# A change to a kernel

A Trainium2 kernel in raw Bass. Each change is traced through the code before it is run; then its result is given, and at the end why.

## The inputs

The reference program's inputs, by name, type and shape:

~~~text
x: float32 [6250, 512]
src: int32 [106250]
dst: int32 [106250]
edge_weight: float32 [106250]
L0_gnn_W_gcn: float32 [512, 128]
L0_gnn_b_gcn: float32 [128]
L0_gnn_W_fc: float32 [512, 128]
L0_gnn_b_fc: float32 [512]
L1_gnn_virt_h: float32 [1, 512]
L1_gnn_virt_edge_index: int32 [2, 1]
L1_gnn_Wq: float32 [512, 512]
L1_gnn_Wk: float32 [512, 512]
L1_gnn_Wv: float32 [512, 512]
L1_gnn_bn_gamma: float32 [512]
L1_gnn_bn_beta: float32 [512]
~~~

## The kernel

This version passes the check below. Parts that the changes do not touch are left out, as marked.

~~~python
import concourse.bass as bass
from concourse import mybir
from contextlib import ExitStack
P = 128
# ... lines 5 to 11 stand in the diff
AX = mybir.AxisListType
LN_EPS, BN_EPS, Z_EPS = 1e-5, 1e-5, 1e-6
CLIP = 5.0
def run_steps(engine, count, ahead, behind, step, ring=RING, peeled=None):
    first = -(-(behind + ring) // ring) if peeled is None else peeled
    last = max(first, (count - 1 - ahead) // ring)
    for s in range(-ahead, ring * first if last > first else count + behind):
        step(s // ring, s % ring)
    if last > first:
        with engine.Fori(first, last) as turn:
            for place in range(ring):
                step(turn, place)
# ... lines 24 to 29 stand in the diff
        self.turn, self.r = turn + (place + by) // ring, (place + by) % ring
        self.fixed = isinstance(self.turn, int)
        self.n = self.turn * ring + self.r
        self.exists = not self.fixed or 0 <= self.n < count
    def wait(self, engine, sem, back=0, per=1):
        if not self.fixed or self.n - back >= 0:
            engine.wait_ge(sem, (self.n + (1 - back)) * per)
    def wait_gathered(self, engine, sems, per=32):
        if not self.fixed or 0 <= self.n:
            engine.wait_ge(sems[self.r], (self.turn + 1) * per)
    def wait_ring(self, engine, sems, per, back=0):
        if not self.fixed or self.turn - back >= 0:
            engine.wait_ge(sems[self.r], (self.turn + (1 - back)) * per)
def build_program(nc, x, src, dst, edge_weight, W_gcn, b_gcn, W_fc, b_fc, Wq, Wk, Wv, gamma, beta, out):
    N, D = x.shape
    E = src.shape[0]
    HID = W_gcn.shape[1]
    HEADS = 8
    DH = D // HEADS
    KT = D // P
    NB = -(-N // P)
    NC = -(-E // CHUNK)
    NG = -(-NC // P)
    NW = 2 * NB
# ... lines 54 to 61 left out
    MODULUS = 1 << NB.bit_length()
# ... lines 63 to 65 left out
    AW = D + HEADS
    HALF = AW // 2
    HD = D // 2
    WT = N - (NW - 1) * WINDOW
# ... lines 70 to 76 left out
    with ctx:
        def sb(name, shape, dt=f32):
            return ctx.enter_context(nc.sbuf_tensor(name, shape, dt))
        def sem(name):
            return ctx.enter_context(nc.semaphore(name))
# ... lines 82 to 86 left out
        x1_dram = dram("x1_rows", (NB * P, D))
        h1_dram = dram("h1_rows", (NB * P, D))
# ... lines 89 to 91 left out
        att = sb("att", [P, NW * HALF])
# ... lines 93 to 102 left out
            def take(self, *shape, dt=f32):
                n = 1
                for s in shape:
                    n *= s
                v = att[:, self.at:self.at + n]
                self.at += n
                assert self.at <= NW * HALF, "tables"
                if dt != f32:
                    v = v.bitcast(dt)
                if len(shape) == 2:
                    v = v.rearrange("p (a b) -> p a b", a=shape[0])
                return v
# ... lines 115 to 139 left out
            def take(self, *shape):
                n = 1
                for s in shape:
                    n *= s
                assert self.at + n <= ARENA, "arena"
                v = arena[:, self.at:self.at + n]
                self.at += n
                if len(shape) == 2:
                    v = v.rearrange("p (a b) -> p a b", a=shape[0])
                if len(shape) == 3:
                    v = v.rearrange("p (a b c) -> p a b c", a=shape[0], b=shape[1])
                return v
# ... lines 152 to 157 stand in the diff
        bias_fc = c.take(D)
# ... lines 159 to 168 left out
        x_in = c.take(D)
        x1 = c.take(D)
        h1 = c.take(D)
        h1T = c.take(D)
# ... lines 173 to 179 left out
        message = message_at.rearrange("p r t (h w) -> p r t h w", h=HEADS)
        product = c.take(2, 2, D)
# ... lines 182 to 195 stand in the diff
            for low, high in ((0, half), (half, count)):
                reach = range(max(0, low - blocks + 1) // P, min(NG - 1, (high - 1) // P) + 1)
# ... lines 198 to 244 left out
        bank = ctx.enter_context(nc.psum_tensor("bank", [P, 8, 512], f32))
# ... lines 246 to 272 left out
        windows_ready = sem("windows_ready")
# ... lines 274 to 284 stand in the diff
                self.stats_done = sem(f"{tag}_stats_done")
# ... lines 286 to 293 left out
                self.projected = sem(f"{tag}_projected")
# ... lines 295 to 298 left out
        projected = sem("projected")
        kv_projected = sem("kv_projected")
        h1_ready = sem("h1_ready")
        h1T_ready = sem("h1T_ready")
        x_back = sem("x_back")
# ... lines 304 to 310 left out
        v_evacuated = sem("v_evacuated")
        kv_stored = sem("kv_stored")
        kv_free = sem("kv_free")
# ... lines 314 to 319 stand in the diff
        index_ready = sem("index_ready")
# ... lines 321 to 338 left out
        message1_ready = sem("message1_ready")
# ... lines 340 to 362 stand in the diff
# ... lines 363 to 371 left out
            if odd:
                engine.dma_start(to[rest:rest + 1, groups, 0:odd],
                                 frm[full * CHUNK:length].rearrange("(p k) -> p k", p=1)).then_inc(edges_in, 16)
            return (groups > 0) + (rest > 0) + (odd > 0)
        loads = []
        def node_rows(t, n):
            if isinstance(n, int):
                return t[n * P:min(N, (n + 1) * P), :] if t is x or t is out else t[n * P:(n + 1) * P, :]
            return t[bass.ds(n * P, P), :]
        def used(t, n, tile):
            if isinstance(n, int) and (t is x or t is out):
                return tile[0:min(P, N - n * P)]
            return tile
        def message_of(it, t, heads):
            to = message[:, it.r % RING, t, 0:heads, :]
# ... lines 387 to 395 left out
        def wait_tile(engine, sem, it, t, back=0):
            if not it.fixed or it.n >= back:
                engine.wait_ge(sem, it.n * 2 + (t + 1 - 2 * back))
        def both(t):
            return t.unsqueeze(1).broadcast_to([P, 2, HD])
# ... lines 401 to 409 stand in the diff
            return engine.value_load(at, min_val=0, max_val=NB - 1)
# ... lines 411 to 414 left out
        def each_counted(engine, it, block_end):
# ... lines 416 to 425 left out
# ... lines 426 to 433 stand in the diff
            return engine.value_load(at, min_val=0, max_val=NW - 1)
        @block.sync
        def _(sp):
# ... lines 437 to 440 left out
            sp.dma_start(w_fc_rows, W_fc.rearrange("(k p) n -> p k n", p=P)).then_inc(weights_in, 16)
            sp.dma_start(b_gcn_col[:, :], b_gcn.rearrange("(p a) -> p a", a=1)).then_inc(weights_in, 16)
            sp.dma_start(bias_fc, b_fc.rearrange("(a n) -> a n", a=1).broadcast_to([P, D])).then_inc(weights_in, 16)
# ... lines 444 to 446 left out
            def step0(turn, place):
# ... lines 448 to 554 stand in the diff
# ... lines 555 to 570 left out
            with pool.If(unsorted > 0):
                pool.dma_start(dst_padded.rearrange("(g p) k -> p g k", p=P), dst_raw).then_inc(dst_stored, 16)
# ... lines 573 to 579 stand in the diff
                    for to, frm in zip(staged, (rank_int, dst_raw, src_raw, w_rows.bitcast(i32))):
# ... lines 581 to 593 stand in the diff
# ... lines 594 to 596 left out
            def gather0(turn, place):
# ... lines 598 to 604 stand in the diff
                        in_offset=bass.IndirectOffsetOnAxis(ap=gather_rows[:, 2 * it.r + t:2 * it.r + t + 1], axis=0),
# ... lines 606 to 612 stand in the diff
                    in_offset=bass.IndirectOffsetOnAxis(ap=gather_rows[:, 2 * it.r + t:2 * it.r + t + 1], axis=0),
                ).then_inc(kv_gathered[it.r], 16)
            def step2(turn, place):
                ahead = Item(turn, place, 3, PAIRS, TURN)
# ... lines 617 to 623 stand in the diff
                if ahead.exists:
                    if ahead.r % RING == 0:
# ... lines 626 to 632 stand in the diff
                    it.wait(pool, weight_ready)
# ... lines 634 to 658 stand in the diff
# ... lines 659 to 667 left out
            if it.exists:
                it.wait(act, s.turned)
                it.wait(act, s.projected, back=2)
# ... lines 671 to 673 left out
        def _(act):
            run_steps(act, NB, 0, 2, lambda turn, place: node_act(act, n0, turn, place))
            act.wait_ge(tables_ready, 1)
# ... lines 677 to 687 stand in the diff
                nc.scalar.activation(h1T, bank[:, 4, :], ACT.Copy).then_inc(h1T_ready, 1)
            def edges0(turn, place):
# ... lines 690 to 696 stand in the diff
                def block_end(blocks):
# ... lines 698 to 718 stand in the diff
                if it.exists:
# ... lines 720 to 725 left out
                if it.exists and it.r % RING == 0:
# ... lines 727 to 733 stand in the diff
                it = Item(turn, place, 0, PAIRS, TURN)
                if it.exists:
                    it.wait(act, clipped)
                    it.wait(act, att_summed, back=RING, per=2)
                    nc.scalar.activation(message[:, it.r % RING, :, :, DH], score[:, it.r % 2, :, :], ACT.Exp,
                                         scale=DH ** -0.5).then_inc(weight_ready, 1)
# ... lines 740 to 746 left out
            def squares(turn, place):
# ... lines 748 to 754 stand in the diff
            run_steps(act, NB, 0, 0, squares)
            act.wait_ge(bn_var_ready, 1)
            nc.scalar.activation(scale_b, scale_b, ACT.Sqrt).then_inc(bn_std_ready, 1)
        def rank_edges(dve):
# ... lines 759 to 763 left out
            with dve.Fori(0, NG * P) as row:
                dve.wait_ge(row_in, row * 16 + 16)
# ... lines 766 to 795 left out
        def _(dve):
# ... lines 797 to 879 left out
            dve.wait_ge(fcT_in_psum, 1)
            nc.vector.tensor_copy(w_fcT, bank[:, 0, :]).then_inc(fcT_ready, 1)
            def node_stats(s, turn, place):
                it = Item(turn, place, 0, NB)
                if it.exists:
                    it.wait_ring(dve, s.x_in, 16)
# ... lines 886 to 892 stand in the diff
                                            ALU.add).then_inc(s.var_ready, 1)
                it = Item(turn, place, -1, NB)
                if it.exists:
# ... lines 896 to 898 left out
                    nc.vector.scalar_tensor_tensor(shift[:, it.r:it.r + 1], mean_var[:, it.r, 0:1], -1.0,
                                                   scale[:, it.r:it.r + 1], ALU.mult, ALU.mult).then_inc(s.norm_ready, 1)
# ... lines 901 to 926 left out
            nc.vector.memset(att[:, 0:NW * HALF - 6 * NS], 0.0).then_inc(windows_ready, 1)
            for r in range(RING):
# ... lines 929 to 948 stand in the diff
                dve.wait_ge(x1_std_ready, blocks)
                nc.vector.reciprocal(scale[:, 0:1], scale[:, 0:1]).then_inc(x1_scale_ready, 1)
# ... lines 951 to 959 stand in the diff
                it = Item(turn, place, 2, FP, LP)
                if it.exists:
                    it.wait(dve, summed, back=LP)
                    for t in range(2):
                        last = nc.vector.tensor_scalar(onehot_w[:, 2 * it.r + t, :], column[:, :],
                                                       pair_scalar(dst_in_block, it, t), pair_scalar(weight_of, it, t),
# ... lines 966 to 980 stand in the diff
                ended = Item(turn, place, -3, PAIRS, TURN)
                def add_tile(t):
# ... lines 983 to 985 left out
                    to = att[:, bass.ds(window * HALF, HALF)]
                    nc.vector.scalar_tensor_tensor(to, to, pair_scalar(same_window, ended, t), bank[:, 4 + t, 0:HALF],
                                                   ALU.mult, ALU.add).then_inc(att_added, 1)
# ... lines 989 to 1005 left out
                if it.exists:
                    it.wait(dve, product_ready)
                    nc.vector.tensor_reduce(score[:, it.r % 2, :, :].rearrange("p t h -> p (t h)"),
                                            product[:, it.r % 2, :, :].rearrange("p t (h d) -> p (t h) d", h=HEADS),
                                            AX.X, ALU.add).then_inc(score_ready, 1)
# ... lines 1011 to 1017 left out
            flat_z = recip_z.rearrange("p b h -> p (b h)")
            def row(it):
                return att[:, it.n * AW:it.n * AW + D] if it.fixed else att[:, bass.ds(it.n * AW, D)]
# ... lines 1021 to 1038 stand in the diff
            link(nc.vector.tensor_scalar(mean_b, mean_b, 1.0 / N, None, ALU.mult))
            def center(turn, place):
                it = Item(turn, place, 0, NB)
                nc.vector.tensor_tensor(row2(it), row2(it), both(mean_b), ALU.subtract).then_inc(centered, 1)
# ... lines 1043 to 1045 left out
            link(nc.vector.tensor_tensor(scale_b, scale_b, bank[:, 1, HD:D], ALU.add))
# ... lines 1047 to 1061 stand in the diff
                for k in range(KT):
# ... lines 1063 to 1089 left out
            def step0(turn, place):
# ... lines 1091 to 1096 left out
                if it.exists:
# ... lines 1098 to 1102 left out
                    last.then_inc(n0.projected, 1)
# ... lines 1104 to 1109 left out
            for g in range(NG):
                nc.tensor.matmul(bank[:, 6, 0:NW - 1], ones[:, :], passed[:, g, :], start=(g == 0), stop=(g == NG - 1))
            select_rows(window_halves, (dst_rows, src_rows), window_selects_ready).then_inc(windows_in_psum, 1)
# ... lines 1113 to 1136 stand in the diff
                    it.wait_ring(pe, xg_gathered, 32)
# ... lines 1138 to 1142 left out
                    last.then_inc(summed, 1)
# ... lines 1144 to 1163 stand in the diff
                nc.tensor.matmul(bank[:, place, 0:P], zeros[0:1, :], zeros[0:1, :], start=True, stop=False)
# ... lines 1165 to 1176 stand in the diff
                if it.exists:
                    windows = [slot_window(pe, it, t) for t in range(2)]
# ... lines 1179 to 1185 stand in the diff
                    last.then_inc(queries_ready, 1)
                it = Item(turn, place, 3, PAIRS, TURN)
# ... lines 1188 to 1194 stand in the diff
                    last.then_inc(onehot_turned, 1)
# ... lines 1196 to 1208 left out
            def row(it):
                return att[:, it.n * AW:it.n * AW + D] if it.fixed else att[:, bass.ds(it.n * AW, D)]
            def sum_nodes(to, it, frm):
                if it.fixed and it.n == NB - 1:
                    nc.tensor.matmul(to[:, 0:HD], block_ones[:, :], frm[:, 0:HD], start=False, stop=False)
                    return nc.tensor.matmul(to[:, HD:D], tail_ones[:, :], frm[:, HD:D], start=False, stop=True)
# ... lines 1215 to 1221 stand in the diff
            run_steps(pe, NB, 0, 0, sum_rows, ROWS)
            def sum_squares(turn, place):
# ... lines 1224 to 1226 left out
                last.then_inc(var_summed if it.fixed and it.n == NB - 1 else square_read, 1)
# ... lines 1228 to 1246 left out
~~~

## The check

Each version is built for the chip and then run in the instruction-level simulator with its race detector on. The run must end, and the outputs must be finite and agree with the reference within bounds. A version can fail by a data race, a semaphore race, a deadlock, NaN or inf, wrong values, a read of memory that it has not written, or a refusal by the build. The simulator fills memory that was never written with NaN and refuses most reads of bytes that still belong to an earlier tile.

## Change 1, to the kernel above

~~~diff
--- before.py
+++ after.py
@@ -5,7 +5,7 @@
 CHUNK = P
 WINDOW = P // 2
 RING = 4
-LONG = 16
+LONG = 24
 f32, i32 = mybir.dt.float32, mybir.dt.int32
 ALU = mybir.AluOpType
 ACT = mybir.ActivationFunctionType
@@ -24,6 +24,8 @@
         for s in range(ring * last, count + behind):
             step(s // ring, s % ring)
 ROWS = 8
+XROWS = 16
+XAHEAD = 13
 GROUP = 4
 class Item:
     def __init__(self, turn, place, by, count, ring=RING):
@@ -152,6 +154,7 @@
         w_gcn = sb("w_gcn", [P, KT, HID])
         b_gcn_col = sb("b_gcn_col", [P, 1])
         w_fc_rows = sb("w_fc_rows", [P, KT, HID])[:, :, :]
+        beta_b = w_fc_rows.rearrange("p k n -> p (k n)")
         c = Carver()
         w_qkv = c.take(KT, 3 * D)
         w_fcT = c.take(D)
@@ -182,14 +185,13 @@
         score = c.take(2, 2, HEADS)
         q_ring = c.take(QR * D)
         c = Carver()
-        x1_in = c.take(ROWS, D)
+        x1_in = c.take(XROWS, D)
         h1_in = c.take(ROWS, D)
         square = c.take(RING, D)
         recip_z = c.take(NB, HEADS)
         mean_b = c.take(HD)
         scale_b = c.take(HD)
         gamma_b = c.take(HD)
-        beta_b = c.take(HD)
         def halves(count, blocks):
             half = -(-count // 2)
             found = []
@@ -274,11 +276,7 @@
         fcT_in_psum = sem("fcT_in_psum")
         fcT_ready = sem("fcT_ready")
         w_qkv_in = sem("w_qkv_in")
-        act_go = sem("act_go")
-        pool_go = sem("pool_go")
-        pe_go = sem("pe_go")
-        sp_go = sem("sp_go")
-        vec_go = sem("vec_go")
+        go = sem("go")
         class NodeSems:
             def __init__(self, tag):
                 self.x_in = [sem(f"{tag}_x_in{r}") for r in range(RING)]
@@ -314,6 +312,8 @@
         hidden_ready = sem("hidden_ready")
         fc_done = sem("fc_done")
         x1_ready = sem("x1_ready")
+        beta_in = sem("beta_in")
+        x1_with_beta = sem("x1_with_beta")
         q_evacuated = sem("q_evacuated")
         k_evacuated = sem("k_evacuated")
         rows_stored = sem("rows_stored")
@@ -340,23 +340,20 @@
         att_summed = sem("att_summed")
         att_added = sem("att_added")
         norm_in = sem("norm_in")
-        z_ready = sem("z_ready")
         h1_back = [sem(f"h1_back{r}") for r in range(ROWS)]
-        x1_back = [sem(f"x1_back{r}") for r in range(ROWS)]
+        x1_back = [sem(f"x1_back{r}") for r in range(XROWS)]
         attended = sem("attended")
-        with_h = [sem(f"with_h{n}") for n in ("_even", "_odd")]
+        with_h = sem("with_h")
         mean_summed = sem("mean_summed")
-        mean_ready = sem("mean_ready")
         centered = sem("centered")
         squared = sem("squared")
         square_read = sem("square_read")
         var_summed = sem("var_summed")
         bn_var_ready = sem("bn_var_ready")
         bn_std_ready = sem("bn_std_ready")
-        x1_biased = sem("x1_biased")
         scaled = sem("scaled")
         y_ready = sem("y_ready")
-        y_stored = [sem(f"y_stored{r}") for r in range(ROWS)]
+        y_stored = [sem(f"y_stored{r}") for r in range(RING)]
         block = ctx.enter_context(nc.Block())
         def load_chunks(engine, to, frm, length):
             full = length // CHUNK
@@ -401,9 +398,6 @@
         def halves_of(t, n):
             rows = t[n * P:(n + 1) * P, :] if isinstance(n, int) else t[bass.ds(n * P, P), :]
             return rows.rearrange("(s d) (w f) -> s d w f", s=2, w=2)
-        def wait_with_h(engine, it, back=0):
-            if not it.fixed or it.n >= back:
-                engine.wait_ge(with_h[it.r % 2], it.turn * (ROWS // 2) + (it.r // 2 + 1 - back // 2))
         def slot_block(engine, it, t):
             at = it.n * 2 + t
             at = block_of[0:1, at:at + 1] if it.fixed else block_of[0:1, bass.ds(at, 1)]
@@ -426,8 +420,6 @@
             with engine.If(ends > 0):
                 block_end(engine.snap(ends // COUNTS))
                 rest(1)
-        def before_last(blocks, back=1):
-            return nc.s_assert_within((blocks + (MODULUS - back)) % MODULUS, 1, NB - 1)
         def slot_window(engine, it, t):
             at = it.n * 2 + t
             at = window_of[0:1, at:at + 1] if it.fixed else window_of[0:1, bass.ds(at, 1)]
@@ -448,107 +440,118 @@
                 it = Item(turn, place, 3, NB)
                 if it.exists:
                     it.wait(sp, n0.h_ready, back=RING)
-                    sp.sem_inc(sp_go, 1)
+                    sp.sem_inc(go, 1)
                     sp.dma_start(used(x, it.n, xt[:, it.r, :]), node_rows(x, it.n)).then_inc(n0.x_in[it.r], 16)
                 it = Item(turn, place, -5, NB)
                 if it.exists:
                     it.wait(sp, n0.evacuated)
-                    sp.sem_inc(sp_go, 1)
+                    sp.sem_inc(go, 1)
                     sp.dma_start(node_rows(xg_dram, it.n), xg_out[:, it.r, :]).then_inc(n0.stored[it.r], 16)
             run_steps(sp, NB, 3, 5, step0)
             for r in range(RING):
                 sp.wait_ge(n0.stored[r], 16 * len(range(r, NB, RING)))
             sp.sem_inc(kv_free, 1)
+            sp.sem_inc(rows_stored, 64)
+            sp.wait_ge(fcT_in_psum, 1)
+            sp.dma_start(beta_b, beta.rearrange("(a n) -> a n", a=1).broadcast_to([P, D])).then_inc(beta_in, 16)
             def step1(turn, place):
-                it = Item(turn, place, 1, NB)
-                if it.exists:
-                    it.wait(sp, x1_ready, back=1)
-                    sp.sem_inc(sp_go, 1)
-                    sp.dma_start(used(x, it.n, x_in), node_rows(x, it.n)).then_inc(x_back, 16)
                 it = Item(turn, place, 0, NB)
                 if it.exists:
-                    it.wait(sp, h1_ready)
-                    sp.sem_inc(sp_go, 1)
+                    it.wait(sp, x1_with_beta)
+                    sp.sem_inc(go, 1)
+                    it.wait(sp, h1_ready, back=-1)
+                    sp.sem_inc(go, 1)
                     for w in range(2):
                         nodes = slice(w * WINDOW, (w + 1) * WINDOW)
-                        for to, frm in ((x1_dram, x1), (h1_dram, h1)):
+                        for to, frm in ((x1_dram, x_in), (h1_dram, h1)):
                             sp.dma_start(halves_of(to, it.n)[:, :, w, :].rearrange("s d f -> d s f"),
                                          frm[nodes].rearrange("d (s f) -> d s f", s=2)).then_inc(rows_stored, 16)
+                it = Item(turn, place, 1, NB)
+                if it.exists:
+                    it.wait(sp, rows_stored, per=64)
+                    sp.sem_inc(go, 1)
+                    sp.dma_start(used(x, it.n, x_in), node_rows(x, it.n)).then_inc(x_back, 16)
                 it = Item(turn, place, -1, NB)
-                if it.exists:
-                    it.wait(sp, v_evacuated)
-                    sp.sem_inc(sp_go, 1)
-                    it.wait(sp, k_evacuated)
-                    sp.sem_inc(sp_go, 1)
+                if it.fixed and it.n < 0:
+                    sp.wait_ge(v_evacuated, it.n + 3)
+                    sp.wait_ge(k_evacuated, it.n + 3)
+                    sp.wait_ge(q_evacuated, it.n + 3)
+                    sp.sem_inc(kv_free, 1)
+                elif it.exists:
+                    it.wait(sp, v_evacuated, back=-2)
+                    sp.sem_inc(go, 1)
+                    it.wait(sp, k_evacuated, back=-2)
+                    sp.sem_inc(go, 1)
                     sp.dma_start(node_rows(kv_dram, it.n), kv_out).then_inc(kv_stored, 16)
-                    it.wait(sp, q_evacuated)
-                    sp.sem_inc(sp_go, 1)
+                    it.wait(sp, q_evacuated, back=-2)
+                    sp.sem_inc(go, 1)
                     sp.dma_start(node_rows(q_dram, it.n), q_out).then_inc(kv_stored, 16)
                     it.wait(sp, kv_stored, per=32)
                     sp.sem_inc(kv_free, 1)
             run_steps(sp, NB, 1, 1, step1)
-            sp.wait_ge(rows_stored, 64 * NB)
-            sp.wait_ge(q_evacuated, NB)
-            sp.wait_ge(h1T_ready, NB)
+            sp.wait_ge(rows_stored, 64 * NB + 64)
+            sp.wait_ge(q_evacuated, NB + 2)
+            sp.wait_ge(h1T_ready, NB + 1)
             for w in range(QR):
                 sp.dma_start(q_ring[0:WINDOW, w * D:(w + 1) * D],
                              q_dram[w * WINDOW:(w + 1) * WINDOW, :]).then_inc(q_loaded, 16)
                 sp.wait_ge(q_loaded, 16 * (w + 1))
-                sp.sem_inc(sp_go, 1)
+                sp.sem_inc(go, 1)
             with sp.Fori(1, NW // QR) as turn:
                 for place in range(QR):
                     slots = sp.value_load(slots_through[0:1, bass.ds(turn * QR + (place - QR), 1)], min_val=1, max_val=TS)
                     sp.wait_ge(queries_ready, (slots + 1) // 2)
-                    sp.sem_inc(sp_go, 1)
+                    sp.sem_inc(go, 1)
                     sp.dma_start(q_ring[0:WINDOW, place * D:(place + 1) * D],
                                  q_dram[bass.ds((turn * QR + place) * WINDOW, WINDOW), :]).then_inc(q_loaded, 16)
                     sp.wait_ge(q_loaded, turn * (16 * QR) + 16 * (place + 1))
-                    sp.sem_inc(sp_go, 1)
+                    sp.sem_inc(go, 1)
             for w in range(NW // QR * QR, NW):
                 slots = sp.value_load(slots_through[0:1, w - QR:w - QR + 1], min_val=1, max_val=TS)
                 sp.wait_ge(queries_ready, (slots + 1) // 2)
-                sp.sem_inc(sp_go, 1)
+                sp.sem_inc(go, 1)
                 place = w % QR
                 sp.dma_start(q_ring[0:WINDOW, place * D:(place + 1) * D],
                              q_dram[w * WINDOW:(w + 1) * WINDOW, :]).then_inc(q_loaded, 16)
                 sp.wait_ge(q_loaded, 16 * (w + 1))
-                sp.sem_inc(sp_go, 1)
+                sp.sem_inc(go, 1)
             sp.wait_ge(att_added, TS)
-            for to, frm in ((gamma_b, gamma), (beta_b, beta)):
-                for half in range(2):
-                    sp.dma_start(to[half * WINDOW:(half + 1) * WINDOW, :],
-                                 frm[half * HD:(half + 1) * HD].rearrange("(a n) -> a n", a=1).broadcast_to([WINDOW, HD])
-                                 ).then_inc(norm_in, 16)
+            for half in range(2):
+                sp.dma_start(gamma_b[half * WINDOW:(half + 1) * WINDOW, :],
+                             gamma[half * HD:(half + 1) * HD].rearrange("(a n) -> a n", a=1).broadcast_to([WINDOW, HD])
+                             ).then_inc(norm_in, 16)
             def step_h(turn, place):
                 it = Item(turn, place, 6, NB, ROWS)
                 if it.exists:
-                    wait_with_h(sp, it, back=ROWS)
-                    sp.sem_inc(sp_go, 1)
+                    it.wait(sp, with_h, back=ROWS)
+                    sp.sem_inc(go, 1)
                     sp.dma_start(h1_in[:, it.r, :], node_rows(h1_dram, it.n)).then_inc(h1_back[it.r], 16)
             run_steps(sp, NB, 6, 0, step_h, ROWS)
             def step_y(turn, place):
-                it = Item(turn, place, 5, NB, ROWS)
-                if it.exists:
-                    it.wait_ring(sp, y_stored, 32, back=1)
-                    sp.sem_inc(sp_go, 1)
+                it = Item(turn, place, XAHEAD, NB, XROWS)
+                if it.exists:
+                    old = Item(turn, place, XAHEAD - XROWS, NB, RING * 4)
+                    if not old.fixed or old.n >= 0:
+                        sp.wait_ge(y_stored[old.r % RING], old.turn * 128 + (old.r // RING + 1) * 32)
+                    sp.sem_inc(go, 1)
                     sp.dma_start(x1_in[:, it.r, :], node_rows(x1_dram, it.n)).then_inc(x1_back[it.r], 16)
-                it = Item(turn, place, 0, NB, ROWS)
+                it = Item(turn, place, 0, NB, XROWS)
                 if it.exists:
                     it.wait(sp, y_ready)
-                    sp.sem_inc(sp_go, 1)
+                    sp.sem_inc(go, 1)
                     for half in range(2):
                         cols = slice(half * HD, (half + 1) * HD)
                         frm = x1_in[half * WINDOW:(half + 1) * WINDOW, it.r, :].rearrange("d (w f) -> d w f", w=2)
                         if it.fixed and it.n == NB - 1:
                             low = it.n * P
-                            sp.dma_start(out[low:low + WINDOW, cols], frm[:, 0, :]).then_inc(y_stored[it.r], 16)
-                            sp.dma_start(out[low + WINDOW:N, cols], frm[0:WT, 1, :]).then_inc(y_stored[it.r], 16)
+                            sp.dma_start(out[low:low + WINDOW, cols], frm[:, 0, :]).then_inc(y_stored[it.r % RING], 16)
+                            sp.dma_start(out[low + WINDOW:N, cols], frm[0:WT, 1, :]).then_inc(y_stored[it.r % RING], 16)
                         else:
                             rows = out[it.n * P:(it.n + 1) * P, cols] if it.fixed else out[bass.ds(it.n * P, P), cols]
-                            sp.dma_start(rows.rearrange("(w d) f -> d w f", w=2), frm).then_inc(y_stored[it.r], 16)
-            run_steps(sp, NB, 5, 0, step_y, ROWS)
-            for r in range(ROWS):
-                sp.wait_ge(y_stored[r], 32 * len(range(r, NB, ROWS)) + (32 if (NB - 1) % ROWS == r else 0))
+                            sp.dma_start(rows.rearrange("(w d) f -> d w f", w=2), frm).then_inc(y_stored[it.r % RING], 16)
+            run_steps(sp, NB, XAHEAD, 0, step_y, XROWS)
+            for r in range(RING):
+                sp.wait_ge(y_stored[r], 32 * len(range(r, NB, RING)) + (32 if (NB - 1) % RING == r else 0))
         @block.gpsimd
         def _(pool):
             nc.gpsimd.memset(dst_raw, NONE).then_inc(padded, 1)
@@ -573,7 +576,7 @@
                 pool.wait_ge(dst_stored, 16)
                 with pool.Fori(0, NG * P) as row:
                     pool.wait_ge(row_read, row + 1)
-                    pool.sem_inc(pool_go, 1)
+                    pool.sem_inc(go, 1)
                     pool.dma_start(row_raw, dst_padded[bass.ds(row, 1), :].broadcast_to([P, CHUNK])).then_inc(row_in, 16)
                 pool.wait_ge(ranked, 1)
                 with pool.Fori(0, NG * CHUNK) as col:
@@ -581,13 +584,13 @@
                         last = nc.gpsimd.tensor_copy(to, frm.rearrange("p g k -> p (g k)")[:, bass.ds(col, 1)])
                     last.then_inc(column_staged, 1)
                     pool.wait_ge(column_staged, col + 1)
-                    pool.sem_inc(pool_go, 1)
+                    pool.sem_inc(go, 1)
                     for to, frm, out_sem in zip(ordered, staged[1:], column_out):
                         pool.indirect_dma_start(out=to, out_offset=bass.IndirectOffsetOnAxis(ap=staged[0], axis=0),
                                                 in_=frm, in_offset=None).then_inc(out_sem, 16)
                     for out_sem in column_out:
                         pool.wait_ge(out_sem, col * 16 + 16)
-                        pool.sem_inc(pool_go, 1)
+                        pool.sem_inc(go, 1)
                 for to, frm in zip((dst_raw, src_raw, w_rows.bitcast(i32)), ordered):
                     pool.dma_start(to, frm.rearrange("(g p k) a -> p g (k a)", g=NG, p=P)).then_inc(reordered, 16)
                 pool.wait_ge(reordered, 48)
@@ -598,7 +601,7 @@
                 it = Item(turn, place, 0, FP, LP)
                 it.wait(pool, index_ready)
                 it.wait(pool, summed, back=LP)
-                pool.sem_inc(pool_go, 1)
+                pool.sem_inc(go, 1)
                 for t in range(2):
                     pool.indirect_dma_start(
                         out=xg_in[:, 2 * it.r + t, :], out_offset=None, in_=xg_dram,
@@ -606,7 +609,7 @@
                     ).then_inc(xg_gathered[it.r], 16)
             run_steps(pool, FP, 0, 0, gather0, LP, peeled=1)
             pool.wait_ge(kv_stored, 32 * NB)
-            pool.wait_ge(rows_stored, 64 * NB)
+            pool.wait_ge(rows_stored, 64 * NB + 64)
             def gather_kv(it, t):
                 pool.indirect_dma_start(
                     out=kv_in[:, it.r % RING, t, :], out_offset=None, in_=kv_dram,
@@ -617,7 +620,7 @@
                 it = Item(turn, place, 0, PAIRS, TURN)
                 if it.exists:
                     it.wait(pool, score_ready)
-                    pool.sem_inc(pool_go, 1)
+                    pool.sem_inc(go, 1)
                     flat = score[:, it.r % 2, :, :]
                     limit = CLIP * DH ** 0.5
                     nc.gpsimd.tensor_scalar(flat, flat, limit, -limit, ALU.min, ALU.max).then_inc(clipped, 1)
@@ -626,7 +629,7 @@
                         pool.wait_ge(index2_ready, ahead.turn * (TURN // RING) + (ahead.r // RING + 1))
                     ahead.wait(pool, message1_ready, back=RING)
                     ahead.wait(pool, message0_ready, back=RING)
-                    pool.sem_inc(pool_go, 1)
+                    pool.sem_inc(go, 1)
                     gather_kv(ahead, 0)
                     gather_kv(ahead, 1)
                 if it.exists:
@@ -634,25 +637,6 @@
                     it.wait(pool, att_summed, back=RING, per=2)
                     nc.gpsimd.tensor_tensor(*message_of(it, 0, POOL_HEADS), ALU.mult).then_inc(message0_ready, 1)
             run_steps(pool, PAIRS, 3, 0, step2, TURN)
-            def attend_odd(turn, place):
-                it = Item(turn, place, 0, NB, ROWS)
-                if it.r % 2 == 1:
-                    it.wait_ring(pool, h1_back, 16)
-                    pool.sem_inc(pool_go, 1)
-                    it.wait(pool, attended)
-                    pool.sem_inc(pool_go, 1)
-                    to = att[:, it.n * AW:it.n * AW + D] if it.fixed else att[:, bass.ds(it.n * AW, D)]
-                    nc.gpsimd.tensor_tensor(to, square[:, it.r % RING, :], h1_in[:, it.r, :],
-                                            ALU.add).then_inc(with_h[1], 1)
-            run_steps(pool, NB, 0, 0, attend_odd, ROWS)
-            pool.wait_ge(norm_in, 64)
-            def bias2(turn, place):
-                it = Item(turn, place, 2, NB, ROWS)
-                if it.exists:
-                    it.wait_ring(pool, x1_back, 16)
-                    to = x1_in[:, it.r, :].rearrange("p (w f) -> p w f", w=2)
-                    nc.gpsimd.tensor_tensor(to, to, both(beta_b), ALU.add).then_inc(x1_biased, 1)
-            run_steps(pool, NB, 2, 0, bias2, ROWS)
         def node_act(act, s, turn, place):
             it = Item(turn, place, 0, NB)
             if it.exists:
@@ -677,11 +661,11 @@
             act.wait_ge(weights_in, 64)
             def attention_rows(count):
                 act.wait_ge(kv_projected, count)
-                act.sem_inc(act_go, 1)
+                act.sem_inc(go, 1)
                 act.wait_ge(kv_free, count)
                 nc.scalar.activation(kv_out[:, 0:D], bank[:, 5, :], ACT.Copy).then_inc(k_evacuated, 1)
                 act.wait_ge(projected, count)
-                act.sem_inc(act_go, 1)
+                act.sem_inc(go, 1)
                 nc.scalar.activation(q_out, bank[:, 7, :], ACT.Copy).then_inc(q_evacuated, 1)
             def turned_rows(count):
                 act.wait_ge(turned, count)
@@ -690,7 +674,7 @@
                 it = Item(turn, place, LP, FP, LP)
                 if it.exists:
                     it.wait_ring(act, xg_gathered, 32, back=1)
-                    act.sem_inc(act_go, 1)
+                    act.sem_inc(go, 1)
                     nc.scalar.activation(gather_rows[:, 2 * it.r:2 * it.r + 2], pair_columns(first_rows, it),
                                          ACT.Copy).then_inc(index_ready, 1)
                 it = Item(turn, place, -1, FP, LP)
@@ -698,21 +682,19 @@
                     act.wait_ge(closed, blocks)
                     nc.scalar.activation(hidden, wide[:, bass.ds(sum_bank(blocks), P)], ACT.Identity,
                                          bias=b_gcn_col[:, :]).then_inc(hidden_ready, 1)
-                    with act.If(blocks > 1):
-                        turned_rows(before_last(blocks))
-                    with act.If(blocks > 2):
-                        attention_rows(before_last(blocks, 2))
+                    turned_rows(blocks)
+                    attention_rows(blocks)
                     act.wait_ge(x1_var_ready, blocks)
                     nc.scalar.activation(scale[:, 0:1], spread[:, 0:1], ACT.Sqrt).then_inc(x1_std_ready, 1)
                     act.wait_ge(x1_norm_ready, blocks)
                     nc.scalar.activation(h1, x1, ACT.Relu, bias=shift[:, 0:1], scale=scale[:, 0:1]).then_inc(h1_ready, 1)
                 each_counted(act, it, block_end)
             run_steps(act, FP, LP, 1, edges0, LP, peeled=1)
-            attention_rows(NB - 1)
-            turned_rows(NB)
-            attention_rows(NB)
+            attention_rows(NB + 1)
+            turned_rows(NB + 1)
+            attention_rows(NB + 2)
             act.wait_ge(kv_stored, 32 * NB)
-            act.wait_ge(rows_stored, 64 * NB)
+            act.wait_ge(rows_stored, 64 * NB + 64)
             scaled_heads = [(0, h) for h in range(POOL_HEADS, HEADS)] + [(1, h) for h in range(HEADS)]
             def step2(turn, place):
                 it = Item(turn, place, 2, PAIRS, TURN)
@@ -727,7 +709,7 @@
                     count = min(RING, PAIRS - it.n) if it.fixed else RING
                     for i in range(-TURN, -RING):
                         Item(turn, place, RING + i, PAIRS, TURN).wait_gathered(act, kv_gathered)
-                    act.sem_inc(act_go, 1)
+                    act.sem_inc(go, 1)
                     frm = rows_of[:, it.n * 2:it.n * 2 + 2 * count] if it.fixed else rows_of[:, bass.ds(it.n * 2, 2 * count)]
                     nc.scalar.activation(gather_rows[:, 2 * it.r:2 * it.r + 2 * count], frm,
                                          ACT.Copy).then_inc(index2_ready, 1)
@@ -748,7 +730,7 @@
                 it = Item(turn, place, 0, NB)
                 it.wait(act, centered)
                 it.wait(act, square_read, back=RING)
-                act.sem_inc(act_go, 1)
+                act.sem_inc(go, 1)
                 at = it.n * AW
                 nc.scalar.activation(square[:, it.r, :], att[:, at:at + D] if it.fixed else att[:, bass.ds(at, D)],
                                      ACT.Square).then_inc(squared, 1)
@@ -886,7 +868,7 @@
                     it.wait(dve, s.h_ready, back=RING)
                     nc.vector.bn_stats(stats[:, it.r, :], xt[:, it.r, :]).then_inc(s.stats_done, 1)
                     it.wait(dve, s.stats_done)
-                    dve.sem_inc(vec_go, 1)
+                    dve.sem_inc(go, 1)
                     nc.vector.bn_aggr(mean_var[:, it.r, :], stats[:, it.r, :]).then_inc(s.aggr_done, 1)
                     it.wait(dve, s.aggr_done)
                     nc.vector.tensor_scalar(spread[:, it.r:it.r + 1], mean_var[:, it.r, 1:2], LN_EPS, None,
@@ -929,20 +911,22 @@
                 dve.wait_ge(n0.stored[r], 16 * len(range(r, NB, RING)))
             nc.vector.memset(zeros, 0.0).then_inc(zeros_ready, 1)
             dve.wait_ge(weights_in, 64)
+            dve.wait_ge(beta_in, 16)
+            nc.vector.memset(h1T, 0.0)
+            nc.vector.memset(h1, 0.0).then_inc(h1_ready, 1)
             def first_residual(blocks):
                 dve.wait_ge(x_back, blocks * 16)
                 nc.vector.tensor_tensor(x_in, x_in, bias_fc, ALU.add).then_inc(x_with_bias, 1)
-                with dve.If(blocks > 1):
-                    dve.wait_ge(rows_stored, before_last(blocks) * 64)
-                    dve.sem_inc(vec_go, 1)
+                dve.wait_ge(rows_stored, blocks * 64)
+                dve.sem_inc(go, 1)
                 dve.wait_ge(x_with_bias, blocks)
-                dve.sem_inc(vec_go, 1)
+                dve.sem_inc(go, 1)
                 dve.wait_ge(fc_done, blocks)
                 nc.vector.tensor_tensor(x1, x_in, bank[:, 4, :], ALU.add).then_inc(x1_ready, 1)
                 dve.wait_ge(x1_ready, blocks)
                 nc.vector.bn_stats(stats[:, 0, :], x1).then_inc(x1_stats, 1)
                 dve.wait_ge(x1_stats, blocks)
-                dve.sem_inc(vec_go, 1)
+                dve.sem_inc(go, 1)
                 nc.vector.bn_aggr(mean_var[:, 0, :], stats[:, 0, :]).then_inc(x1_aggr, 1)
                 dve.wait_ge(x1_aggr, blocks)
                 nc.vector.tensor_scalar(spread[:, 0:1], mean_var[:, 0, 1:2], LN_EPS, None, ALU.add).then_inc(x1_var_ready, 1)
@@ -951,9 +935,10 @@
                 dve.wait_ge(x1_scale_ready, blocks)
                 nc.vector.scalar_tensor_tensor(shift[:, 0:1], mean_var[:, 0, 0:1], -1.0, scale[:, 0:1],
                                                ALU.mult, ALU.mult).then_inc(x1_norm_ready, 1)
+                nc.vector.tensor_tensor(x_in, x1, beta_b, ALU.add).then_inc(x1_with_beta, 1)
             def values_out(count):
                 dve.wait_ge(kv_free, count)
-                dve.sem_inc(vec_go, 1)
+                dve.sem_inc(go, 1)
                 dve.wait_ge(kv_projected, count)
                 nc.vector.tensor_copy(kv_out[:, D:2 * D], bank[:, 6, :]).then_inc(v_evacuated, 1)
             def edges0(turn, place):
@@ -966,15 +951,14 @@
                                                        ALU.is_equal, ALU.mult)
                     last.then_inc(onehot_w_ready, 1)
                 def block_end(blocks):
-                    with dve.If(blocks > 2):
-                        values_out(before_last(blocks, 2))
+                    values_out(blocks)
                     first_residual(blocks)
                 each_counted(dve, Item(turn, place, -1, FP, LP), block_end)
             run_steps(dve, FP, 2, 1, edges0, LP, peeled=1)
-            values_out(NB - 1)
-            values_out(NB)
+            values_out(NB + 1)
+            values_out(NB + 2)
             dve.wait_ge(kv_stored, 32 * NB)
-            dve.wait_ge(rows_stored, 64 * NB)
+            dve.wait_ge(rows_stored, 64 * NB + 64)
             nc.vector.memset(onehotT[WINDOW:P, :, :, :], 0.0)
             nc.vector.memset(q_ring[WINDOW:P, :], 0.0).then_inc(rows_cleared, 1)
             def step2(turn, place):
@@ -1021,18 +1005,20 @@
             def row2(it):
                 return row(it).rearrange("p (w f) -> p w f", w=2)
             def attend(turn, place):
+                it = Item(turn, place, 1, NB, ROWS)
+                if it.exists:
+                    v = att[:, it.n * AW:(it.n + 1) * AW] if it.fixed else att[:, bass.ds(it.n * AW, AW)]
+                    v = v.rearrange("p (h w) -> p h w", h=HEADS)[:, :, 0:DH]
+                    rz = flat_z[:, it.n * HEADS:(it.n + 1) * HEADS] if it.fixed else flat_z[:, bass.ds(it.n * HEADS, HEADS)]
+                    it.wait(dve, with_h, back=RING)
+                    nc.vector.tensor_tensor(square[:, it.r % RING, :].rearrange("p (h d) -> p h d", h=HEADS), v,
+                                            rz.unsqueeze(2).broadcast_to([P, HEADS, DH]), ALU.mult).then_inc(attended, 1)
                 it = Item(turn, place, 0, NB, ROWS)
-                v = att[:, it.n * AW:(it.n + 1) * AW] if it.fixed else att[:, bass.ds(it.n * AW, AW)]
-                v = v.rearrange("p (h w) -> p h w", h=HEADS)[:, :, 0:DH]
-                part = square[:, it.r % RING, :]
-                rz = flat_z[:, it.n * HEADS:(it.n + 1) * HEADS] if it.fixed else flat_z[:, bass.ds(it.n * HEADS, HEADS)]
-                wait_with_h(dve, it, back=RING)
-                nc.vector.tensor_tensor(part.rearrange("p (h d) -> p h d", h=HEADS), v, rz.unsqueeze(2).broadcast_to([P, HEADS, DH]), ALU.mult).then_inc(attended, 1)
-                if it.r % 2 == 0:
+                if it.exists:
                     it.wait_ring(dve, h1_back, 16)
                     it.wait(dve, attended)
-                    nc.vector.tensor_tensor(row(it), part, h1_in[:, it.r, :], ALU.add).then_inc(with_h[0], 1)
-            run_steps(dve, NB, 0, 0, attend, ROWS)
+                    nc.vector.tensor_tensor(row(it), square[:, it.r % RING, :], h1_in[:, it.r, :], ALU.add).then_inc(with_h, 1)
+            run_steps(dve, NB, 1, 0, attend, ROWS)
             dve.wait_ge(mean_summed, 1)
             link(nc.vector.tensor_copy(mean_b, bank[:, 0, 0:HD]))
             link(nc.vector.tensor_tensor(mean_b, mean_b, bank[:, 0, HD:D], ALU.add))
@@ -1047,15 +1033,18 @@
             nc.vector.tensor_scalar(scale_b, scale_b, 1.0 / N, BN_EPS, ALU.mult, ALU.add).then_inc(bn_var_ready, 1)
             dve.wait_ge(bn_std_ready, 1)
             link(nc.vector.reciprocal(scale_b, scale_b))
-            dve.wait_ge(norm_in, 64)
+            dve.wait_ge(norm_in, 32)
             link(nc.vector.tensor_tensor(scale_b, scale_b, gamma_b, ALU.mult))
             def finish(turn, place):
-                it = Item(turn, place, 0, NB, ROWS)
-                nc.vector.tensor_tensor(row2(it), row2(it), both(scale_b), ALU.mult).then_inc(scaled, 1)
-                it.wait(dve, scaled)
-                it.wait(dve, x1_biased)
-                nc.vector.tensor_tensor(x1_in[:, it.r, :], row(it), x1_in[:, it.r, :], ALU.add).then_inc(y_ready, 1)
-            run_steps(dve, NB, 0, 0, finish, ROWS)
+                it = Item(turn, place, 1, NB, XROWS)
+                if it.exists:
+                    nc.vector.tensor_tensor(row2(it), row2(it), both(scale_b), ALU.mult).then_inc(scaled, 1)
+                it = Item(turn, place, 0, NB, XROWS)
+                if it.exists:
+                    it.wait(dve, scaled)
+                    it.wait_ring(dve, x1_back, 16)
+                    nc.vector.tensor_tensor(x1_in[:, it.r, :], row(it), x1_in[:, it.r, :], ALU.add).then_inc(y_ready, 1)
+            run_steps(dve, NB, 1, 0, finish, XROWS)
         @block.tensor
         def _(pe):
             def turn_rows(s, it, to):
@@ -1113,24 +1102,29 @@
             pe.wait_ge(windows_ready, 1)
             def banks_free(count):
                 pe.wait_ge(q_evacuated, count)
-                pe.sem_inc(pe_go, 1)
+                pe.sem_inc(go, 1)
                 pe.wait_ge(k_evacuated, count)
-                pe.sem_inc(pe_go, 1)
+                pe.sem_inc(go, 1)
                 pe.wait_ge(v_evacuated, count)
-                pe.sem_inc(pe_go, 1)
+                pe.sem_inc(go, 1)
             def turn_h1(count):
                 pe.wait_ge(h1_ready, count)
                 for k in range(KT):
                     last = nc.tensor.transpose(bank[:, 4, k * P:(k + 1) * P], h1[:, k * P:(k + 1) * P], ident[:, :])
                 last.then_inc(turned, 1)
-            def project(count):
-                pe.wait_ge(h1T_ready, count)
+            def products():
                 for i, done in ((1, None), (2, kv_projected), (0, projected)):
                     for k in range(KT):
                         last = nc.tensor.matmul(bank[:, 4 + i if i else 7, :], h1T[:, k * P:(k + 1) * P],
                                                 w_qkv[:, k, i * D:(i + 1) * D], start=(k == 0), stop=(k == KT - 1))
                     if done is not None:
                         last.then_inc(done, 1)
+            def project(count):
+                pe.wait_ge(h1T_ready, count)
+                products()
+            pe.wait_ge(h1_ready, 1)
+            pe.sem_inc(go, 1)
+            products()
             def edges0(turn, place):
                 it = Item(turn, place, 0, FP, LP)
                 if it.exists:
@@ -1144,20 +1138,16 @@
                 def block_end(blocks):
                     nc.tensor.matmul(wide[:, bass.ds(sum_bank(blocks), P)], zeros[0:1, :], zeros[0:1, :], start=False,
                                      stop=True).then_inc(closed, 1)
-                    with pe.If(blocks > 1):
-                        turn_h1(before_last(blocks))
+                    turn_h1(blocks)
                     pe.wait_ge(hidden_ready, blocks)
-                    pe.sem_inc(pe_go, 1)
+                    pe.sem_inc(go, 1)
                     nc.tensor.matmul(wide[:, bass.ds(sum_bank(blocks), P)], zeros[0:1, :], zeros[0:1, :], start=True,
                                      stop=False)
-                    with pe.If(blocks > 1):
-                        pe.wait_ge(h1T_ready, before_last(blocks))
-                        pe.sem_inc(pe_go, 1)
+                    pe.wait_ge(h1T_ready, blocks)
+                    pe.sem_inc(go, 1)
                     nc.tensor.matmul(bank[:, 4, :], hidden, w_fcT, start=True, stop=True).then_inc(fc_done, 1)
-                    with pe.If(blocks > 1):
-                        with pe.If(blocks > 2):
-                            banks_free(before_last(blocks, 2))
-                        project(before_last(blocks))
+                    banks_free(blocks)
+                    project(blocks)
                 each_counted(pe, it, block_end)
             pe.wait_ge(zeros_ready, 1)
             for place in range(GROUP):
@@ -1165,12 +1155,10 @@
             run_steps(pe, FP, 0, 0, edges0, LP, peeled=1)
             for place in range(GROUP):
                 nc.tensor.matmul(bank[:, place, 0:P], zeros[0:1, :], zeros[0:1, :], start=False, stop=True)
-            turn_h1(NB)
-            banks_free(NB - 1)
-            project(NB)
-            pe.wait_ge(q_evacuated, NB)
-            pe.wait_ge(k_evacuated, NB)
-            pe.wait_ge(v_evacuated, NB)
+            turn_h1(NB + 1)
+            banks_free(NB + 1)
+            project(NB + 1)
+            banks_free(NB + 2)
             pe.wait_ge(rows_cleared, 1)
             def step2(turn, place):
                 it = Item(turn, place, 1, PAIRS, TURN)
@@ -1179,7 +1167,7 @@
                     it.wait(pe, onehotT_ready)
                     it.wait(pe, product_ready, back=2)
                     pe.wait_ge(q_loaded, windows[1] * 16 + 16)
-                    pe.sem_inc(pe_go, 1)
+                    pe.sem_inc(go, 1)
                     for t in range(2):
                         last = nc.tensor.matmul(bank[:, 2 * (it.r % 2) + t, :], onehotT[:, it.r % 2, t, :],
                                                 q_ring[:, bass.ds(windows[t] % QR * D, D)], start=True, stop=True)
@@ -1188,7 +1176,7 @@
                 if it.exists:
                     it.wait(pe, onehot_ready)
                     it.wait(pe, onehotT_ready, back=2)
-                    pe.sem_inc(pe_go, 1)
+                    pe.sem_inc(go, 1)
                     for t in range(2):
                         last = nc.tensor.transpose(bank[0:WINDOW, 6 + it.r % 2, t * P:(t + 1) * P], onehot[:, it.r, t, :],
                                                    ident[:, :])
@@ -1215,7 +1203,7 @@
                 return nc.tensor.matmul(to, block_ones[:, :], frm, start=(it.fixed and it.n == 0), stop=False)
             def sum_rows(turn, place):
                 it = Item(turn, place, 0, NB, ROWS)
-                wait_with_h(pe, it)
+                it.wait(pe, with_h)
                 last = sum_nodes(bank[:, 0, :], it, row(it))
                 if it.fixed and it.n == NB - 1:
                     last.then_inc(mean_summed, 1)
~~~

### Trace

1. Hunks, in order.
 - `LONG` 16→24; new `XROWS = 16`, `XAHEAD = 13`.
 - `beta_b` becomes a view of `w_fc_rows`; `x1_in` grows from 8 to 16 rows.
 - Five `*_go` semaphores become `go`. `beta_in` and `x1_with_beta` are new; `with_h` is single; `y_stored` has 4, `x1_back` 16; `z_ready`, `mean_ready`, `x1_biased` leave.
 - `before_last` and `wait_with_h` leave.
 - SP: seed `rows_stored` with 64, load beta, reordered `step1`, new `step_h`/`step_y` waits.
 - Pool loses `attend_odd` and `bias2`. ACT, DVE and PE lose the `If` guards and gain one dummy h1 and one dummy projection; final counts become NB+1 and NB+2.
 - DVE: `attend` and `finish` run one item ahead.

2. Does `go` race? Every printed use is `sem_inc(go, 1)` and none is a wait, so no wait can be met by the wrong engine's increment.

3. Who writes `beta_b` before `x_in, x1, beta_b`? SP waits `fcT_in_psum` ≥ 1, so the transposes of `w_fc_rows` are done, then loads it; DVE waits `beta_in` ≥ 16. The view is KT*HID wide; `w_fcT` and `hidden` imply HID = P, so it is D wide. DVE itself waits `fcT_in_psum` before the node phase, so SP is not stuck there.

4. The dummy round. DVE clears `h1T`, then `h1` with `h1_ready` = 1. Vector is a strict FIFO by the Trainium skill's TensorE page, and PE waits for the second memset. PE's `products()` writes banks 5, 6, 7: earlier readers? DVE has waited for every `n0.stored`, which SP issues only after `evacuated`, and the DVE readers of bank 6 precede the memset in its queue. `kv_projected` = `projected` = 1. The wait on `w_qkv_in` is in left-out lines; no printed line decides it.

5. Block 1 by hand. PE: `closed` 1, `turn_h1(1)` on the zero h1, `turned` 1. ACT: hidden, `turned_rows(1)` gives `h1T_ready` 1, `attention_rows(1)` needs `kv_projected` 1 and `kv_free` 1 (SP's first increment), giving k and q evacuated 1. DVE: `values_out(1)` gives v 1. PE: fc into bank 4 after `h1T_ready` 1, `banks_free(1)` passes, `project(1)` gives `kv_projected` 2. DVE: `x_back` 16, `rows_stored` ≥ 64 from the seed, x1, then `x1_norm_ready`, then `x_in` = x1 + beta. ACT: `h1_ready` 2. Nothing waits backwards.

6. SP `step1`. At s=-1: the load of x 0 waits `rows_stored` 64 (seed); item -2 waits evacuations 1, and `kv_free` becomes 2. At s=0: `x1_with_beta` 1, `h1_ready` 2, stores (total 128), load of x 1 at 128, item -1 waits evacuations 2, `kv_free` 3. At s=1: stores (192), load of x 2, item 0 waits evacuations 3 and stores kv 0, `kv_free` 4. Is node 0 really evacuation 3? Real h1 number 1 is turned by `turn_h1(2)`, projected by `project(2)` as `kv_projected` 3, evacuated by count 3: yes. `attention_rows(4)` needs `kv_free` 4, which comes after `kv_stored` 32, so `kv_out` is free.

7. Middle block b: `kv_free` b needs SP s=b-3, whose waits are `x1_with_beta` b-2, `h1_ready` b-1, evacuations b-1, all from earlier blocks. The x load for b comes at s=b-2 and needs `h1_ready` b, from block b-1. No cycle. Last: node NB-1 needs evacuation NB+2; `project(NB+1)` gives `kv_projected` NB+2 and `kv_free` NB+2 follows node NB-2. SP's and PE's final waits agree with these totals.

8. Overwrites. x1 at b+1: DVE waits `rows_stored` 64(b+1), which needs SP past `h1_ready` b+1, so ACT has read x1 and `h1` is stored. `h1` at b is also read by `turn_h1(b)`; ACT has waited `turned` b. `x_in` is rewritten after `x1_ready` was waited for; reloaded only after its stores finished. Tail rows of the last tile keep the previous tile's finite values. `h1T` is rewritten after `turned`, which follows the preceding projection in PE order. Bank 4: fc waits `h1T_ready` b; the next transpose waits `h1_ready` b+1, after DVE's read.

9. The seed on a DMA semaphore. The Trainium skill's DMA page advises a dedicated semaphore that is 0 at first DMA use; here it is 64. Each wait still asks for an exact full total with one block of four stores in flight, and DVE passes 64 before `x1_with_beta` 1 can allow a store. The counts are sound; whether a checker dislikes the seed is not shown.

10. `attend`: s=-1 makes square 0; s=0 makes square 1, then waits `attended` 1 and `h1_back[0]` 16 and writes row 0. Square n waits `with_h` ≥ n-3, so n-4 is finished. Row n ends at n*AW+D, and the read for n+1 begins at (n+1)*AW. SP reloads `h1_in` after `with_h` ≥ n-7, for the same slot of 8. PE waits n+1 on the single counter. NB-1 closes without an extra item.

11. `step_y`: load n=s+13 replaces n-16=s-3. At s=3: `old` n=0, `y_stored[0]` ≥ 32; nodes 0 only are issued in that class, since 4 is later. Dynamic turn 1, place 0: `old.turn` 0, r 13, `y_stored[1]` ≥ 128, nodes 1, 5, 9, 13: exact. The next of that class, 17, is unissued. Final waits add 32 for the class of NB-1, whose halves are stored by two DMAs each.

12. `finish`: scale of n+1 is issued, then `scaled` ≥ n+1, `x1_back` full, add. beta was added in row layout before the halves were split, so each feature keeps its beta. `norm_in` gets two DMAs, 32, and the wait is 32. Phase-3 buffers first load after `att_added` TS, so the enlarged `x1_in` lies over idle bytes.

13. `LONG` = 24 divides by RING and by 2. Its users, the `ARENA` size and the semaphore total stand in left-out lines; no total can be formed.

14. Ranking: no certain fault is found. The riskiest new access is DVE's write of `x_in` with x1 + beta against SP's store and reload; it is closed by `it.wait(sp, x1_with_beta)` and `it.wait(sp, rows_stored, per=64)`. Remaining risk is space in unseen sizes, and the seeded semaphore. The forecast is that it passes.

Verdict before the run: it passes the check (chance of passing: 77 in 100).

### Result

The version passed the check. It also gave the right result on a Trainium2 chip.

## Why change 1 passed

A near version read memory that it had not written, or went out of bounds:

~~~text
RuntimeError: Attempt to read data for psum tensor bank (id: 1) accessed memory that's partially uninitialized
~~~

From that version to this one:

~~~diff
--- before.py
+++ after.py
@@ -913,4 +913,5 @@
             dve.wait_ge(weights_in, 64)
             dve.wait_ge(beta_in, 16)
+            nc.vector.memset(h1T, 0.0)
             nc.vector.memset(h1, 0.0).then_inc(h1_ready, 1)
             def first_residual(blocks):
@@ -1100,6 +1101,4 @@
             select_rows(window_halves, (dst_rows, src_rows), window_selects_ready).then_inc(windows_in_psum, 1)
             pe.wait_ge(windows_ready, 1)
-            pe.sem_inc(kv_projected, 1)
-            pe.sem_inc(projected, 1)
             def banks_free(count):
                 pe.wait_ge(q_evacuated, count)
@@ -1114,6 +1113,5 @@
                     last = nc.tensor.transpose(bank[:, 4, k * P:(k + 1) * P], h1[:, k * P:(k + 1) * P], ident[:, :])
                 last.then_inc(turned, 1)
-            def project(count):
-                pe.wait_ge(h1T_ready, count)
+            def products():
                 for i, done in ((1, None), (2, kv_projected), (0, projected)):
                     for k in range(KT):
@@ -1122,4 +1120,10 @@
                     if done is not None:
                         last.then_inc(done, 1)
+            def project(count):
+                pe.wait_ge(h1T_ready, count)
+                products()
+            pe.wait_ge(h1_ready, 1)
+            pe.sem_inc(go, 1)
+            products()
             def edges0(turn, place):
                 it = Item(turn, place, 0, FP, LP)
~~~

The riskiest place is the first block. With the `If(blocks > 2)` guards gone, `attention_rows(1)` copies `bank[:, 5, :]` and `bank[:, 7, :]`, and `values_out(1)` copies `bank[:, 6, :]`, before any real h1 has been projected.

The near version opened the waits with `pe.sem_inc(kv_projected, 1)` and `pe.sem_inc(projected, 1)`. The counts were right, but the two increments wrote nothing. Of those banks, the printed lines before the first block write only `bank[:, 6, 0:NW - 1]`; other earlier writes would stand in left-out lines. The message reports a read of `bank` that is "partially uninitialized". It does not name the bank or the reader; one of these three copies is likely.

This version runs `products()` instead. Its matmuls write all D columns of banks 5, 6 and 7, and the same two increments now ride on them. Their operand is defined too: `nc.vector.memset(h1T, 0.0)` precedes the `h1` memset that raises `h1_ready`, on which PE waits. The Trainium skill's TensorE page gives VectorE as strict FIFO.

The copied zeros go nowhere. For `it.n < 0` SP only increments `kv_free`, and node 0 is stored after evacuation 3, the first of real data.

The deciding rule comes from the message: a count does not make bytes written, and the simulator refuses the read.

The trace in hindsight. The forecast was right. Steps 4 and 5 decided it: `products()` writes banks 5, 6 and 7 before the first evacuation, which is where the near version failed, though neither step names unwritten PSUM as the danger. Step 6 shows that the placeholder rows are never stored.

Recounted: `kv_projected` reaches NB+2, `rows_stored` reaches 64*NB+64, and `y_stored[1]` ≥ 128 covers nodes 1, 5, 9 and 13.

Steps 4 and 13 left the `w_qkv_in` wait, the space and the semaphore total to left-out lines. The pass settles those for the tested sizes, and also that the seeded `rows_stored` of step 9 is accepted by the checker.

To carry over. When guards around the first trips of a pipeline are replaced by placeholder rounds, check that each early read has a real earlier write of every byte as well as a satisfied count, and that the placeholder results are never stored.
